# A change to a kernel

A Trainium2 kernel in raw Bass. Each change is traced through the code before it is run; then its result is given, and at the end why.

## The inputs

The reference program's inputs, by name, type and shape:

~~~text
x: float32 [16, 256, 512]
ctx_1024: float32 [16, 256, 512]
L0_attn_norm_w: float32 [512]
L0_attn_Wq: float32 [512, 512]
L0_attn_Wk: float32 [512, 512]
L0_attn_Wv: float32 [512, 512]
L0_attn_Wbeta: float32 [8, 512]
L0_attn_bbeta: float32 [8]
L0_attn_Wig: float32 [8, 512]
L0_attn_big: float32 [8]
L0_attn_Wog: float32 [8, 512]
L0_attn_bog: float32 [8]
L0_attn_Wout: float32 [512, 512]
L0_attn_bout: float32 [512]
L0_ffn_gamma: float32 [512]
L0_ffn_beta: float32 [512]
L0_ffn_gate_w: float32 [8, 512]
L0_ffn_w1: float32 [8, 512, 2048]
L0_ffn_b1: float32 [8, 2048]
L0_ffn_w2: float32 [8, 2048, 512]
L0_ffn_b2: float32 [8, 512]
~~~

## The kernel

This version passes the check below. Parts that the changes do not touch are left out, as marked.

~~~python
import math
from contextlib import ExitStack
import numpy as np
import concourse.bass as bass
from concourse import mybir
F32 = mybir.dt.float32
F32R = mybir.dt.float32r
ALU = mybir.AluOpType
ACT = mybir.ActivationFunctionType
P = 128
B, L, D = 16, 256, 512
NH, DH = 8, 64
HALF = DH // 2
NT = L // P
KC = D // P
WARM_UP = 13
E, F = 8, 2048
NM = 4
FC = F // P
SC = 4
# ... lines 21 to 27 stand in the diff
DECAY, THETA = 0.9, 10000.0
SBUF_FROM = 16512
class Step:
    def __init__(self, n, i=None, stride=1):
        self.n, self.i, self.stride = n, i, stride
    def __add__(self, k):
        return Step(self.n + k, self.i, self.stride)
    def __sub__(self, k):
        return self + (-k)
    def within(self, count):
        return 0 <= self.n < count
    def after(self, per, done=0):
        at = self.n * per + done
        return at if self.i is None else self.i * (self.stride * per) + at
    def pair(self, per, done=0):
        at = self.n // 2 * per + done
        return at if self.i is None else self.i * per + at
    @property
    def index(self):
        return self.after(1)
    @property
    def odd(self):
        return self.n % 2
# ... lines 51 to 54 left out
def decoder_layer(nc, x, xT, ctx_in, norm_w, wqT, wkT, wvT, wgT, bg,
                  woutT, bout, gamma, beta, w1, b1, w2, b2, rope, decay, out):
    with ExitStack() as scope:
        layer_program(nc, scope, x, xT, ctx_in, norm_w, (wqT, wkT, wvT), wgT, bg,
                      woutT, bout, gamma, beta, w1, b1, w2, b2, rope, decay, out)
def layer_program(nc, scope, x, xT, ctx_in, norm_w, wT, wgT, bg, woutT, bout, gamma, beta, w1, b1, w2, b2,
                  rope, decay, out):
    f_dram = nc.dram_tensor("f_dram", [2, NH * L], F32, kind="Internal").ap()
    rms_dram = nc.dram_tensor("rms_dram", [2, L], F32, kind="Internal").ap()
# ... lines 64 to 74 left out
    def bank(name, cols=512):
        return scope.enter_context(nc.psum_tensor(name, [P, cols], F32))
    def sem(name):
        return scope.enter_context(nc.semaphore(name))
    wqkv_hi = sb("wqkv_hi", [P, KC, 3 * D], F32R)
    wqkv_lo = sb("wqkv_lo", [P, KC, 3 * D], F32R)
    wg_parts = sb("wg_parts", [P, KC, LOW_ROW + NG], F32R)
    wg_hi, wg_lo = wg_parts[:, :, 0:NG], wg_parts[:, :, LOW_ROW:]
# ... lines 83 to 85 left out
    rope_sb = sb("rope_sb", [P, NT, 2 * DH])
    rope_x = sb("rope_x", [P, NT, 2 * DH])
    sums = sb("sums", [P, 2, P], F32R)
    ident = sb("ident", [P, P])
# ... lines 90 to 96 left out
    xT_parts = [sb(f"xT_parts{p}", [P, 2, KC, L], F32R) for p in range(2)]
    xT_hi, xT_lo = [w[:, 0] for w in xT_parts], [w[:, 1] for w in xT_parts]
    xT_raw = sb("xT_raw", [P, KC, L])
    gates = sb("gates", [NG, L])
    gates_sum = sb("gates_sum", [NG, L])
    squares = sb("squares", [P, D])
    rms_rows = sb("rms_rows", [NG, L])
    f_all = sb("f_all", [P, NH, DW])
    decays = sb("decays", [P, NH, DW])
# ... lines 106 to 108 left out
    qkT = sb("qkT", [P, 2, KC, L])
    qT, kT = qkT[:, 0], qkT[:, 1]
    probs = sb("probs", [P, 4, DW])
    yT_hi = sb("yT_hi", [P, KC, L], F32R)
    yT_lo = sb("yT_lo", [P, KC, L], F32R)
# ... lines 114 to 116 left out
    wg_raw = sb("wg_raw", [P, KC, NG])
    normw = sb("normw", [P, KC])
    gate_bias = sb("gate_bias", [NG, 1])
# ... lines 120 to 128 left out
    rms = sb("rms", [P, 2, NT])
    g_tok = sb("g_tok", [P, NT, NH])
    o_tok = sb("o_tok", [P, 2, NT, NH])
    stats = sb("stats_a", [P, NT, 6])
    mean_var = [sb(f"mean_var{n}", [P, NT, 2]) for n in range(2)]
    rstd = sb("rstd", [P, NT])
    shift = sb("shift", [P, NT])
    w_raw = [rot[:, 0:NT, :].rearrange("p j n -> p (j n)").rearrange("p (k n) -> p k n", n=D),
             rot[:, NT:2 * NT, :].rearrange("p j n -> p (j n)").rearrange("p (k n) -> p k n", n=D),
             decays[:].rearrange("p h c -> p (h c)")[:, 0:KC * D].rearrange("p (k n) -> p k n", n=D)]
    wout_raw = over("wout_raw", [P, KC, D], F32, home["ctx_parts"])
    turn = [bank(f"turn{n}") for n in range(2)]
    qk_ps = bank("qk_ps", 1024)
    v_ps = bank("v_ps")
    s_ps = bank("s_ps")
    y_ps = bank("y_ps")
    gate_ps = bank("gate_ps")
# ... lines 146 to 151 stand in the diff
    rms_stored, rms_in, rope_scaled = sem("rms_stored"), sem("rms_in"), sem("rope_scaled")
    xb_done, xT_in = sem("xb_done"), sem("xT_in")
    xT_hi_done, xT_lo_done = sem("xT_hi_done"), sem("xT_lo_done")
    gates_ps, gates_done = sem("gates_ps"), sem("gates_done")
    gates_low_out, gates_added, gates_summed, wg_zero = sem("gates_low_out"), sem("gates_added"), sem("gates_summed"), sem("wg_zero")
    gates_turned, gates_tok = sem("gates_turned"), sem("gates_tok")
    f_stored, f_in, f_cleared, decay_done = sem("f_stored"), sem("f_in"), sem("f_cleared"), sem("decay_done")
    v_mm, qk_mm, v_done, rope_done = sem("v_mm"), sem("qk_mm"), sem("v_done"), sem("rope_done")
    rot_done, qo_done = sem("rot_done"), sem("qo_done")
    qk_turned, qkT_done = sem("qk_turned"), sem("qkT_done")
    s_mm, probs_done = sem("s_mm"), sem("probs_done")
    y_mm, y_hi_done, y_lo_done = sem("y_mm"), sem("y_hi_done"), sem("y_lo_done")
    out_mm, res_done, stats_done = sem("out_mm"), sem("res_done"), sem("stats_done")
    mean_done = [sem(f"mean_done{n}") for n in range(2)]
    eps_scaled, var_eps = sem("eps_scaled"), sem("var_eps")
    minus_mean, rstd_done, shift_done = sem("minus_mean"), sem("rstd_done"), sem("shift_done")
    ctx_squared, mem_mm = sem("ctx_squared"), sem("mem_mm")
# ... lines 169 to 174 left out
    def score_banks(b):
        return (s_ps, gate_ps) if b.n == B - 1 and b.i is None else turn
# ... lines 177 to 227 left out
    up_ps = [v_ps, gate_ps]
# ... lines 229 to 245 left out
    e_res_done, out_done, out_stored = sem("res_done_b"), sem("out_done"), sem("out_stored")
    def late(e, c):
        return e.i is None and e.n == E - 1 and c >= FC - CS
    def hidden_parts(e, c):
        if late(e, c):
            return w1_hi[0][:, c % CS, :], w1_lo[0][:, c % CS, :]
        return hid_hi[c % 2][:], hid_lo[c % 2][:]
    def slab(e, s):
        return (e + s // SC), s % SC
    with nc.Block() as block:
        @block.sync
        def _(sp):
            def load_x(b):
                if b.n >= 2:
                    sp.wait_ge(xb_done, (b - 2).after(1, 1))
                sp.dma_start(x_sb[b.odd][:], x[b.index].rearrange("(j p) d -> p j d", p=P)).then_inc(x_in[b.odd], 16)
            def load_xT(b):
# ... lines 263 to 275 stand in the diff
                    sp.dma_start(rms_dram[b.odd, j * P:(j + 1) * P].rearrange("(p a) -> p a", a=1), rms[:, b.odd, j:j + 1])\
                        .then_inc(rms_stored, 16)
            def spread_rms(b):
                sp.wait_ge(rms_stored, (b - 1).after(32, 32))
                sp.dma_start(rms_rows[:], rms_dram[b.odd].partition_broadcast(NG)).then_inc(rms_in, 16)
            def spread_f(b):
                sp.wait_ge(gates_done, b.after(1, 1))
                sp.dma_start(f_dram[b.odd].rearrange("(h t) -> h t", h=NH), gates[0:NH, :]).then_inc(f_stored, 16)
                sp.wait_ge(f_stored, b.after(16, 16))
# ... lines 285 to 293 stand in the diff
            sp.dma_start(bout_all[:, 0, :], bout.partition_broadcast(P)).then_inc(tables_in, 16)
            sp.dma_start(wout_raw[:], woutT.rearrange("(k p) n -> p k n", p=P)).then_inc(w_in[3], 16)
            spread_f(Step(0))
            sp.dma_start(gamma_sb[:], gamma).then_inc(e_const_in, 16)
            sp.dma_start(beta_sb[:], beta).then_inc(e_const_in, 16)
            sp.dma_start(b1_cols[:], b1).then_inc(e_const_in, 16)
            def body(b):
                if (b + 1).within(B):
                    store_rms(b + 1)
                    spread_rms(b + 1)
                if (b + 2).within(B):
                    load_x(b + 2)
                    load_xT(b + 2)
                if b.within(B):
                    if b.n >= 2:
                        sp.wait_ge(u_done, (b - 2).after(NT, NT))
                    sp.dma_start(c_sb[b.odd][:], ctx_in[b.index].rearrange("(j p) d -> p j d", p=P)).then_inc(ctx_loaded[b.odd], 16)
# ... lines 311 to 368 left out
            sp.wait_ge(decay_done, last.after(NH, NH))
# ... lines 370 to 383 left out
        def _(act):
            def square_x(b):
                act.wait_ge(x_in[b.odd], b.pair(16, 16))
                if b.n >= 1:
                    act.wait_ge(rms_pre, (b - 1).after(1, 1))
                    act.wait_ge(sumsq_done, (b - 1).after(NT, NT))
                for j in range(NT):
                    if j >= 1:
                        act.wait_ge(sumsq_done, b.after(NT, j))
                    act.activation(squares[:], x_sb[b.odd][:, j, :], ACT.Square, scale=float(D) ** -0.5,
                                   accum_out=sumsq[:, j:j + 1]).then_inc(sumsq_done, 1)
            def x_high(b):
                act.wait_ge(xT_in, b.after(16, 16))
                if b.n >= 2:
                    act.wait_ge(qk_mm, (b - 2).after(NT, NT))
                act.activation(xT_hi[b.odd], xT_raw[:], ACT.Copy).then_inc(xT_hi_done, 1)
            def scale_rope(b):
                act.wait_ge(rms_done, b.after(1, 1))
# ... lines 402 to 421 stand in the diff
                    else:
                        act.activation(wout_hi[:, k, :], wout_raw[:, k, :], ACT.Copy).then_inc(w_hi, 1)
            def y_high(b, c):
                act.wait_ge(y_mm, b.after(KC, c + 1))
                if b.n >= 1 and c == 0:
                    act.wait_ge(out_mm, (b - 1).after(NT, NT))
                act.activation(yT_hi[:, c, :], value_bank(b, c)[:, 0:L], ACT.Copy).then_inc(y_hi_done, 1)
            def gate_low(b):
                act.wait_ge(gates_ps, b.after(1, 1))
                if b.n >= 1:
                    act.wait_ge(gates_done, (b - 1).after(1, 1))
                act.activation(gates_sum[:], gate_ps[LOW_ROW:LOW_ROW + NG, 0:L], ACT.Copy).then_inc(gates_low_out, 1)
            def gate(b):
                act.wait_ge(gates_summed, b.after(1, 1))
                if b.n >= 1:
                    act.wait_ge(f_stored, (b - 1).after(16, 16))
                    act.wait_ge(decay_done, (b - 1).after(NH, NH))
                    act.wait_ge(gates_turned, (b - 1).after(1, 1))
                act.activation(gates[:], gates_sum[:], ACT.Sigmoid, bias=gate_bias[:]).then_inc(gates_done, 1)
            def keep_qkT(b, j):
                if b.n >= 1 and j == 0:
                    act.wait_ge(s_mm, (b - 1).after(NH, NH))
                for n, dst in enumerate((qT, kT)):
                    act.wait_ge(qk_turned, b.after(2 * NT, 2 * j + n + 1))
                    act.activation(dst[:, :, j * P:(j + 1) * P], turn[n][:].rearrange("p (k t) -> p k t", k=KC),
                                   ACT.Copy).then_inc(qkT_done, 1)
# ... lines 448 to 454 stand in the diff
                act.wait_ge(ctx_squared, b.after(NT, NT))
                if b.n == 0:
                    act.wait_ge(w_lo, W_OUT)
                act.activation(ctx_hi, c_sb[b.odd][:], ACT.Copy).then_inc(ctx_hi_done, 1)
            def grow_memory(b):
                for j in range(NT):
                    act.wait_ge(mem_mm, b.after(NT, j + 1))
                    if j == 0:
                        act.wait_ge(ctx_lo_done, b.after(1, 1))
                    act.activation(c_sb[b.odd][:, j, :], memory(b)[j], ACT.Identity, bias=one[:],
                                   scale=grow[:, j:j + 1]).then_inc(mem_grown, 1)
            def scale_x2(b):
                act.wait_ge(shift_done, b.after(1, 1))
                for j in range(NT):
                    act.activation(res[:, j, :], res[:, j, :], ACT.Identity, bias=shift[:, j:j + 1],
                                   scale=rstd[:, j:j + 1]).then_inc(x2_done, 1)
            def body(b):
                if (b - 1).within(B) and b.n <= B - 1:
                    keep_qkT(b - 1, 1)
                if (b + 1).within(B) and b.n >= 0:
                    x_high(b + 1)
                    square_x(b + 1)
                if b.n == 0:
                    weights_high(3)
                if b.n == B:
                    expert_normalize(Step(0), 0)
# ... lines 481 to 486 stand in the diff
                    if b.n == B and c == 0:
                        token_high(Step(0), 2)
# ... lines 489 to 508 stand in the diff
                if (b - 1).within(B):
# ... lines 510 to 519 stand in the diff
                if e.i is None and e.n == 0 and s < 2:
                    act.wait_ge(qk_mm, NT * B)
                else:
                    act.wait_ge(up_mm, e.after(FC, CS * (s - 1)))
                act.activation(w1_hi[s % 2][:], w1_raw[s % 2][:], ACT.Copy).then_inc(w1_hi_done, 1)
            def split_w2(e, s):
                e, s = slab(e, s)
                act.wait_ge(w2_in[s % 2], e.after(16 * SC // 2, 16 * (s // 2 + 1)))
                if e.i is None and e.n == 0 and s < 2:
                    if s == 1:
                        act.wait_ge(out_mm, NT * B)
                else:
                    act.wait_ge(down_mm, e.after(FC, CS * (s - 1)))
                act.activation(w2_hi[s % 2][:], w2_raw[s % 2][:], ACT.Copy).then_inc(w2_hi_done, 1)
            def token_high(e, k):
                act.wait_ge(xn_turned, e.after(KC, k + 1))
                act.activation(turn[k % 2][:], turn[k % 2][:], ACT.Identity, bias=beta_sb[:, k:k + 1],
# ... lines 537 to 539 left out
            def expert_normalize(e, n):
# ... lines 541 to 544 left out
                elif n == 0:
# ... lines 546 to 571 left out
        def _(pool):
            pool.memset(ident[:], 0.0).then_inc(ident_zero, 1)
# ... lines 574 to 581 left out
            pool.memset(wg_parts[:, :, NG:LOW_ROW].bitcast(F32), 0.0).then_inc(wg_zero, 1)
            pool.wait_ge(ident_zero, 9)
            pool.affine_select(out=ident[:], in_=ident[:], compare_op=ALU.not_equal, fill=1.0, base=0,
# ... lines 585 to 587 left out
            pool.affine_select(out=diag[:, P:DW], in_=diag[:, P:DW], compare_op=ALU.not_equal, fill=1.0, base=0,
                               pattern=[[-1, L]], channel_multiplier=1).then_inc(ident_made, 1)
            def rms_scale(b):
# ... lines 591 to 596 left out
                scale = rms[:, b.odd, :]
                pool.tensor_tensor(scale, sumsq[:], rms_eps[:], ALU.add).then_inc(rms_pre, 1)
                pool.wait_ge(rms_pre, b.after(1, 1))
                pool.tensor_tensor(scale, scale, minus_half[:], ALU.pow).then_inc(rms_done, 1)
# ... lines 601 to 614 left out
                pool.tensor_tensor(shift[:], mean_var[1][:, :, 0], minus_one[:, 0:NT], ALU.mult).then_inc(minus_mean, 1)
                pool.wait_ge(rstd_done, b.after(1, 1))
                pool.wait_ge(minus_mean, b.after(1, 1))
                pool.tensor_tensor(shift[:], shift[:], rstd[:], ALU.mult).then_inc(shift_done, 1)
            def context_low(b):
                pool.wait_ge(ctx_hi_done, b.after(1, 1))
                if b.n >= 1:
                    pool.wait_ge(mem_mm, (b - 1).after(NT, NT))
                pool.tensor_tensor(ctx_lo, c_sb[b.odd][:], ctx_hi.bitcast(F32), ALU.subtract).then_inc(ctx_lo_done, 1)
            def rotate(b, j):
                pool.wait_ge(rope_done, b.after(NT, j + 1))
                a = rot_a[j]
                pool.tensor_tensor(a, a, rot_b[j], ALU.add).then_inc(rot_done, 1)
                pool.wait_ge(rot_done, b.after(NT, j + 1))
                q = rot_a[j][:, 0:D].rearrange("p (h d) -> p h d", h=NH)
                o = o_tok[:, b.odd, j, :].unsqueeze(2).broadcast_to([P, NH, DH])
                pool.tensor_tensor(q, q, o, ALU.mult).then_inc(qo_done, 1)
# ... lines 632 to 638 stand in the diff
            def body(b):
                if (b + 1).within(B):
                    if b.n == -1:
                        x_low(b + 1)
                    rms_scale(b + 1)
                    if b.n >= 0:
                        x_low(b + 1)
                if (b - 2).within(B):
# ... lines 647 to 661 stand in the diff
                    first_w1_low()
            def expert_scale(e, n):
                pool.wait_ge(e_mean_done[n], e.after(NM, NM))
                pool.tensor_tensor(e_rstd[n][:], e_mean_var[n][:, :, 1], e_ln_eps[:], ALU.add).then_inc(e_var_eps[n], 1)
                pool.tensor_tensor(e_shift[n][:], e_mean_var[n][:, :, 0], minus_one[:], ALU.mult).then_inc(e_minus_mean[n], 1)
                pool.wait_ge(e_var_eps[n], e.after(1, 1))
                pool.tensor_tensor(e_rstd[n][:], e_rstd[n][:], e_minus_half[:], ALU.pow).then_inc(e_rstd_done[n], 1)
                pool.wait_ge(e_minus_mean[n], e.after(1, 1))
                pool.wait_ge(e_rstd_done[n], e.after(1, 1))
                pool.tensor_tensor(e_shift[n][:], e_shift[n][:], e_rstd[n][:], ALU.mult).then_inc(e_shift_done[n], 1)
            def add_b2(e):
                pool.wait_ge(x2_in, e.after(16, 16))
                pool.wait_ge(b2_in, e.after(16, 16))
                pool.wait_ge(xn_done, e.after(NM, NM))
                if e.n >= 1:
                    pool.wait_ge(e_res_done, e.after(NM, 0))
                else:
                    pool.wait_ge(u_done, NT * B)
                pool.tensor_tensor(x2b[:], x2[:], b2_all[:].broadcast_to([P, NM, D]), ALU.add).then_inc(x2b_half, 1)
# ... lines 681 to 718 left out
        def _(dve):
# ... lines 720 to 724 left out
            def weights_low(n, ks=range(KC)):
                for k in ks:
                    dve.wait_ge(w_hi, KC + (1, 2, 0, 3)[n] * KC + k + 1)
                    if n < 3:
                        cols = slice(n * D, (n + 1) * D)
                        dve.scalar_tensor_tensor(out=wqkv_lo[:, k, cols], in0=w_raw[n][:, k, :], scalar=normw[:, k:k + 1],
                                                 in1=wqkv_hi[:, k, cols].bitcast(F32), op0=ALU.mult,
                                                 op1=ALU.subtract).then_inc(w_lo, 1)
                    else:
                        dve.tensor_tensor(wout_lo[:, k, :], wout_raw[:, k, :], wout_hi[:, k, :].bitcast(F32),
                                          ALU.subtract).then_inc(w_lo, 1)
            def sum_gates(b):
                dve.wait_ge(gates_low_out, b.after(1, 1))
                dve.tensor_tensor(gates_sum[:], gate_ps[0:NG, 0:L], gates_sum[:], ALU.add).then_inc(gates_added, 1)
                dve.wait_ge(gates_added, b.after(1, 1))
                if b.n == 0:
                    dve.tensor_tensor(gates_sum[:], gate_ps[0:NG, L:2 * L], gates_sum[:], ALU.mult).then_inc(gates_summed, 1)
# ... lines 742 to 744 left out
            def token_gates(b):
# ... lines 746 to 750 left out
                tok = gate_ps[:, L:L + NT * NG].rearrange("p (j g) -> p j g", g=NG)
                for j in range(NT):
                    dve.tensor_scalar(g_tok[:, j, :], tok[:, j, NH:2 * NH], rms[:, b.odd, j:j + 1], float(DH) ** -0.5,
                                      ALU.mult, ALU.mult).then_inc(gates_tok, 1)
                dve.tensor_copy(o_tok[:, b.odd], tok[:, :, 2 * NH:NG]).then_inc(gates_tok, 1)
# ... lines 756 to 760 left out
            def scan(b, n):
                dve.wait_ge(f_cleared, b.after(1, 1))
                if b.n >= 1:
                    dve.wait_ge(probs_done, (b - 1).after(NH, n + 1))
                dve.tensor_tensor_scan(decays[:, n, :], f_all[:, n, :], diag[:], 0.0, ALU.mult, ALU.add).then_inc(decay_done, 1)
            def gate_v(b, j):
# ... lines 767 to 770 left out
                dve.tensor_tensor(v_sb[b.odd][:, j, :].rearrange("p (h d) -> p h d", h=NH),
                                  v_ps[:].rearrange("p (h d) -> p h d", h=NH),
                                  g_tok[:, j, :].unsqueeze(2).broadcast_to([P, NH, DH]), ALU.mult).then_inc(v_done, 1)
            def rope_parts(b, j):
# ... lines 775 to 781 left out
                def table(lo, hi):
                    return rope_x[:, j:j + 1, lo:hi].broadcast_to([P, 2 * NH, hi - lo])
                dve.tensor_tensor(a, src, table(0, DH), ALU.mult)
                dve.tensor_tensor(s[:, :, 0:HALF], src[:, :, HALF:DH], table(DH, DH + HALF), ALU.mult)
                dve.tensor_tensor(s[:, :, HALF:DH], src[:, :, 0:HALF], table(DH + HALF, 2 * DH), ALU.mult).then_inc(rope_done, 1)
            def weigh(b, n):
                dve.wait_ge(s_mm, b.after(NH, n + 1))
                dve.wait_ge(decay_done, b.after(NH, n + 1))
                if n >= 4:
                    dve.wait_ge(y_mm, b.after(KC, (n - 4) // 2 + 1))
                elif b.n >= 1:
                    dve.wait_ge(y_mm, (b - 1).after(KC, (n + 4) // 2 + 1))
                dve.tensor_tensor(probs[:, n % 4, :], score_banks(b)[n % 2][:, 0:DW], decays[:, n, :], ALU.mult).then_inc(probs_done, 1)
            def y_low(b, c):
                dve.wait_ge(y_hi_done, b.after(KC, c + 1))
                dve.tensor_tensor(yT_lo[:, c, :], value_bank(b, c)[:, 0:L], yT_hi[:, c, :].bitcast(F32),
# ... lines 798 to 805 left out
            def norm_stats(b, n):
# ... lines 807 to 809 left out
                elif n == 1 and b.n >= 1:
# ... lines 811 to 825 left out
            def body(b):
# ... lines 827 to 829 left out
                for n in range(NH):
# ... lines 831 to 835 left out
                    if (b - 1).within(B) and n % 2 == 0:
                        weigh(b - 1, n)
                        weigh(b - 1, n + 1)
                    if b.within(B) and n == 2:
                        token_gates(b)
                        gate_v(b, 0)
                    if (b - 1).within(B) and b.n != B and n in (3, 5, 7):
                        y_low(b - 1, (n - 3) // 2)
                    if b.n == B:
                        first_tokens(n)
                    if b.n == 0 and n == 0:
                        dve.wait_ge(w_lo, W_OF[1])
                    if b.within(B) and n == 3:
                        rope_parts(b, 0)
                        if b.n == 0:
                            gate_v(b, 1)
                            rope_parts(b, 1)
# ... lines 853 to 861 stand in the diff
                if b.within(B) and b.n != 0:
# ... lines 863 to 868 stand in the diff
                    sum_gates(b + 1)
                if (b - 1).within(B):
                    add_residual(b - 1)
                    if b.n == B:
                        split_hidden(Step(0), 0)
                    norm_stats(b - 1, 0)
# ... lines 875 to 887 stand in the diff
                if n == 0:
                    dve.wait_ge(x2_in, e.after(16, 16))
                for m in range(NM):
                    if n == 1:
                        dve.wait_ge(e_res_done, e.after(NM, m + 1))
                    dve.bn_stats(e_stats[n][:, m, :], src[:, m, :]).then_inc(e_stats_done[n], 1)
                dve.wait_ge(e_stats_done[n], e.after(NM, NM))
                dve.memset(moment[:], 0.0)
                for m in range(NM):
                    dve.bn_aggr(e_mean_var[n][:, m, :], e_stats[n][:, m, :]).then_inc(e_mean_done[n], 1)
            def token_low(e, k):
                dve.wait_ge(xnT_hi_done, e.after(KC, k + 1))
                dve.tensor_tensor(xnT_lo[e.odd][:, k, :], turn[k % 2][:], xnT_hi[e.odd][:, k, :].bitcast(F32), ALU.subtract)\
                    .then_inc(xnT_lo_done, 1)
            def split_hidden(e, c):
                dve.wait_ge(gelu_done, e.after(FC, c + 1))
# ... lines 904 to 952 left out
            finish(Step(E - 1))
        @block.tensor
        def _(pe):
            pe.wait_ge(ident_made, 1)
            for _ in range(WARM_UP):
                pe.matmul(gate_ps[:, 0:P], ident[:], ident[:], start=True, stop=True)
            def gate_products(b):
                if b.n == 0:
                    pe.wait_ge(w_lo, W_GATES)
                    pe.wait_ge(wg_zero, 1)
                else:
                    pe.wait_ge(gates_tok, (b - 1).after(NT + 1, NT + 1))
                pe.wait_ge(xT_lo_done, b.after(1, 1))
                pe.matmul(gate_ps[0:LOW_ROW + NG, 0:L], wg_parts[:, 0, :], xT_hi[b.odd][:, 0, :], start=True, stop=False)
                for k in range(KC):
                    pe.matmul(gate_ps[0:NG, 0:L], wg_hi[:, k, :], xT_lo[b.odd][:, k, :], start=False, stop=False)
# ... lines 969 to 979 stand in the diff
                for j in range(NT):
                    mm = pe.matmul(gate_ps[:, L + j * NG:L + (j + 1) * NG], gates[:, j * P:(j + 1) * P],
# ... lines 982 to 987 stand in the diff
                    if b.n >= 1:
# ... lines 989 to 994 stand in the diff
                    pe.wait_ge(rope_done, b.after(NT, 1))
                if b.n == 0 and k == 0 and j == 0:
                    pe.wait_ge(w_lo, W_OF[n])
                tok = slice(j * P, (j + 1) * P)
                mm = exact_product(pe, dst, xT_hi[b.odd][:, k, tok], xT_lo[b.odd][:, k, tok],
                                   wqkv_hi[:, k, n * D:(n + 1) * D], wqkv_lo[:, k, n * D:(n + 1) * D],
                                   k == 0, k == KC - 1)
                if k == KC - 1 and n == 2:
                    mm.then_inc(v_mm, 1)
                if k == KC - 1 and n == 1:
                    mm.then_inc(qk_mm, 1)
            def turn_qk(b, j):
                    pe.wait_ge(qo_done, b.after(NT, j + 1))
                    for n in range(2):
                        if j == 1:
                            pe.wait_ge(qkT_done, b.after(2 * NT, n + 1))
                        elif b.n >= 1:
                            pe.wait_ge(probs_done, (b - 1).after(NH, NH))
                        else:
                            pe.wait_ge(ident_made, 3)
                        for k in range(KC):
                            mm = pe.transpose(turn[n][:, k * P:(k + 1) * P],
                                              rot_a[j][:, n * D + k * P:n * D + (k + 1) * P], ident[:])
                        mm.then_inc(qk_turned, 1)
            def scores(b, c):
                if c == 0:
                    pe.wait_ge(qkT_done, b.after(2 * NT, 2 * NT))
                if c >= 1:
                    pe.wait_ge(probs_done, b.after(NH, 2 * c))
                elif b.n == B - 1 and b.i is None:
                    pe.wait_ge(res_done, (b - 1).after(NT, NT))
                    pe.wait_ge(gates_tok, b.after(NT + 1, NT + 1))
                halves = (slice(0, DH), slice(DH, 2 * DH))
                for rows, bank in zip(halves, score_banks(b)):
                    pe.matmul(bank[:, 0:P], kT[rows, c, P:L], qT[rows, c, P:L], start=True, stop=True)
                for rows, bank in zip(halves, score_banks(b)):
                    pe.matmul(bank[:, P:DW], kT[rows, c, 0:P], qT[rows, c, 0:L], start=True, stop=True).then_inc(s_mm, 1)
            def weighted_values(b, c):
# ... lines 1033 to 1035 left out
                elif c >= 2:
                    pe.wait_ge(y_lo_done, b.after(KC, c - 1))
                elif c == 0 and b.n >= 1:
                    pe.wait_ge(res_done, (b - 1).after(NT, NT))
                y = value_bank(b, c)
                v = v_sb[b.odd]
                pe.wait_ge(probs_done, b.after(NH, 2 * c + 2))
                for n in (2 * c, 2 * c + 1):
                    rows = slice(n % 2 * DH, (n % 2 + 1) * DH)
                    pe.matmul(y[rows, 0:L], v[:, 0, n * DH:(n + 1) * DH], probs[:, n % 4, P:DW],
                              start=True, stop=False)
                for n in (2 * c, 2 * c + 1):
                    rows = slice(n % 2 * DH, (n % 2 + 1) * DH)
                    mm = pe.matmul(y[rows, P:L], v[:, 1, n * DH:(n + 1) * DH], probs[:, n % 4, 0:P],
                                   start=False, stop=True)
                mm.then_inc(y_mm, 1)
            def slot(b, n):
                if b.within(B):
# ... lines 1054 to 1060 stand in the diff
                elif b.n == B:
                    up(Step(0), 0, n - KC)
                if (b - 1).within(B) and b.n != B and n in (2, 4, 6):
                    weighted_values(b - 1, n // 2 - 1)
                if b.within(B):
# ... lines 1066 to 1073 stand in the diff
                if b.n == 0:
                    pe.wait_ge(w_lo, W_OUT)
                for j in range(NT):
                    if j == 0 and b.n == B - 1 and b.i is None:
                        pe.wait_ge(probs_done, b.after(NH, NH))
                    elif j == 0:
                        pe.wait_ge(y_lo_done, b.after(KC, KC - 1))
                    for k in range(KC):
                        if j == 0:
                            pe.wait_ge(y_lo_done, b.after(KC, k + 1))
                        tok = slice(j * P, (j + 1) * P)
                        mm = exact_product(pe, out_banks(b)[j][:], yT_hi[:, k, tok], yT_lo[:, k, tok],
                                           wout_hi[:, k, :], wout_lo[:, k, :], k == 0, k == KC - 1)
                    mm.then_inc(out_mm, 1)
            def cross_memory(b):
                if b.n == 0:
                    pe.wait_ge(sums_made, 1)
                pe.wait_ge(ctx_lo_done, b.after(1, 1))
                if (b + 1).within(B):
                    pe.wait_ge(rope_done, (b + 1).after(NT, NT))
# ... lines 1094 to 1100 left out
            def body(b):
                for n in range(NH):
# ... lines 1103 to 1105 left out
                if b.within(B):
                    turn_qk(b, 0)
# ... lines 1108 to 1113 left out
                if b.n == B - 1:
                    turn_qk(b, 1)
            def turn_tokens(e, k):
# ... lines 1117 to 1120 left out
                for m in range(NM):
                    mm = pe.transpose(turn[k % 2][:, m * P:(m + 1) * P], xn[:, m, k * P:(k + 1) * P], ident[:])
                mm.then_inc(xn_turned, 1)
            def up(e, c, k):
                s = c // CS
                if k == 0:
# ... lines 1127 to 1130 left out
                    elif c == 0:
                        pe.wait_ge(v_done, NT * B)
                    else:
                        pe.wait_ge(probs_done, NH * B)
# ... lines 1135 to 1137 left out
                mm = exact_product(pe, up_ps[c % 2][:], w1_hi[s % 2][:, k, cols], w1_lo[s % 2][:, k, cols],
                                   xnT_hi[e.odd][:, k, :], xnT_lo[e.odd][:, k, :], k == 0, k == KC - 1)
                if k == KC - 1:
                    mm.then_inc(up_mm, 1)
# ... lines 1142 to 1146 left out
            def down(e, c):
# ... lines 1148 to 1150 left out
                for m in range(NM):
                    if c == 0 and e.n >= 1:
                        pe.wait_ge(e_res_done, e.after(NM, m + 1 - NM))
                    elif c == 0 and m < NT:
                        pe.wait_ge(res_done, NT * (B - 1) + m + 1)
                    elif c == 0:
                        pe.wait_ge(mem_grown, NT * (B - 1))
                    mm = down_share(e, c, m)
                mm.then_inc(down_mm, 1)
            def down_tiles(e):
                pe.wait_ge(w2_lo_done, e.after(SC, SC))
                for m in range(NM):
                    for c in range(FC - CS, FC):
                        if m == 0:
                            pe.wait_ge(hid_lo_done, e.after(FC, c + 1))
                        mm = down_share(e, c, m)
                    mm.then_inc(tile_mm, 1)
# ... lines 1168 to 1183 left out
def rope_tables():
    half = np.arange(HALF, dtype=np.float32) / np.float32(HALF)
    inv_freq = np.float32(1.0) / np.float32(THETA) ** half
    angles = np.arange(L, dtype=np.float32)[:, None] * inv_freq[None, :]
# ... lines 1188 to 1195 left out
def kernel(**inputs):
# ... lines 1197 to 1206 left out
    arrays = {
# ... lines 1208 to 1210 left out
        "bg": np.concatenate([arr(a + n) for n in ("bbeta", "big", "bog")]).reshape(NG, 1), "woutT": turned(a + "Wout"), "bout": arr(a + "bout"),
        "gamma": columns(f + "gamma"), "beta": columns(f + "beta"), "w1": arr(f + "w1"), "b1": columns(f + "b1"),
        "w2": arr(f + "w2"), "b2": arr(f + "b2"), "rope": rope_tables(), "decay": decay_tables(),
# ... lines 1214 to 1217 left out
    out = nc.dram_tensor("out_0", (B, L, D), F32, kind="ExternalOutput").ap()
# ... lines 1219 to 1221 left out
~~~

## The check

Each version is built for the chip and then run in the instruction-level simulator with its race detector on. The run must end, and the outputs must be finite and agree with the reference within bounds. A version can fail by a data race, a semaphore race, a deadlock, NaN or inf, wrong values, a read of memory that it has not written, or a refusal by the build. The simulator fills memory that was never written with NaN and refuses most reads of bytes that still belong to an earlier tile.

## Change 1, to the kernel above

~~~diff
--- before.py
+++ after.py
@@ -21,7 +21,7 @@
 CS = FC // SC
 SLAB = F // SC
 NG = 3 * NH
-SCANS = {3: (0, 1), 5: (2, 3, 4, 5), 7: (6, 7)}
+SCANS = {3: (0, 1), 5: (2, 3, 4), 7: (5, 6, 7)}
 LOW_ROW = 32
 DW = P + L
 RMS_EPS, LN_EPS = 1e-6, 1e-5
@@ -146,6 +146,7 @@
     x_in = [sem(f"x_in{p}") for p in range(2)]
     ctx_loaded = [sem(f"ctx_loaded{p}") for p in range(2)]
     w_in, tables_in, const_in = [sem(f"w_in{n}") for n in range(4)], sem("tables_in"), sem("const_in")
+    rope_in = sem("rope_in")
     ident_zero, ident_made, sums_made = sem("ident_zero"), sem("ident_made"), sem("sums_made")
     w_hi, w_lo = sem("w_hi"), sem("w_lo")
     sumsq_done, rms_pre, rms_done = sem("sumsq_done"), sem("rms_pre"), sem("rms_done")
@@ -263,13 +264,12 @@
                 if b.n >= 1:
                     sp.wait_ge(xT_lo_done, (b - 1).after(1, 1))
                 sp.dma_start(xT_raw[:], xT[b.index].rearrange("(k p) t -> p k t", p=P)).then_inc(xT_in, 16)
+            def load_w(n):
+                sp.dma_start(w_raw[n], wT[n].rearrange("(k p) n -> p k n", p=P)).then_inc(w_in[n], 16)
+            load_xT(Step(0))
             sp.dma_start(normw[:], norm_w).then_inc(const_in, 16)
-            load_xT(Step(0))
-            load_x(Step(0))
             sp.dma_start(wg_raw[:], wgT.rearrange("(k p) n -> p k n", p=P)).then_inc(const_in, 16)
             sp.dma_start(gate_bias[:], bg).then_inc(const_in, 16)
-            def load_w(n):
-                sp.dma_start(w_raw[n], wT[n].rearrange("(k p) n -> p k n", p=P)).then_inc(w_in[n], 16)
             def store_rms(b):
                 sp.wait_ge(rms_done, b.after(1, 1))
                 for j in range(NT):
@@ -285,9 +285,11 @@
                 rows = f_dram[b.odd].rearrange("(h t) -> h t", h=NH)
                 sp.dma_start(f_all[:, :, P:DW], rows.partition_broadcast(P)).then_inc(f_in, 16)
                 sp.dma_start(f_all[:, :, 0:P], rows[:, P:L].partition_broadcast(P)).then_inc(f_in, 16)
-            for n in (2, 0, 1):
-                load_w(n)
-            sp.dma_start(rope_sb[:], rope.rearrange("(j p) c -> p j c", p=P)).then_inc(tables_in, 16)
+            load_w(2)
+            load_x(Step(0))
+            load_w(0)
+            sp.dma_start(rope_sb[:], rope.rearrange("(j p) c -> p j c", p=P)).then_inc(rope_in, 16)
+            load_w(1)
             sp.dma_start(memory_raw[:], decay).then_inc(tables_in, 16)
             load_xT(Step(1))
             load_x(Step(1))
@@ -402,20 +404,19 @@
                 if b.n >= 1:
                     act.wait_ge(rope_done, (b - 1).after(NT, NT))
                 else:
-                    act.wait_ge(tables_in, 16 * 3)
+                    act.wait_ge(rope_in, 16)
                 for j in range(NT):
                     act.activation(rope_x[:, j, :], rope_sb[:, j, :], ACT.Copy,
                                    scale=rms[:, b.odd, j:j + 1]).then_inc(rope_scaled, 1)
             act.wait_ge(ident_zero, 9)
             act.activation(warm[:], one[:], ACT.Sigmoid)
             x_high(Step(0))
-            square_x(Step(0))
             act.wait_ge(const_in, 16 * CONSTS)
             for k in range(KC):
                 act.activation(wg_hi[:, k, :], wg_raw[:, k, :], ACT.Copy, scale=normw[:, k:k + 1]).then_inc(w_hi, 1)
-            def weights_high(n):
+            def weights_high(n, ks=range(KC)):
                 act.wait_ge(w_in[n], 16)
-                for k in range(KC):
+                for k in ks:
                     if n < 3:
                         act.activation(wqkv_hi[:, k, n * D:(n + 1) * D], w_raw[n][:, k, :], ACT.Copy,
                                        scale=normw[:, k:k + 1]).then_inc(w_hi, 1)
@@ -448,7 +449,7 @@
             def square_ctx(b):
                 act.wait_ge(ctx_loaded[b.odd], b.pair(16, 16))
                 if b.n == 0:
-                    act.wait_ge(tables_in, 16 * 3)
+                    act.wait_ge(tables_in, 16 * 2)
                 for j in range(NT):
                     c = c_sb[b.odd][:, j, :]
                     act.activation(c, c, ACT.Square, scale=shrink[:, j:j + 1]).then_inc(ctx_squared, 1)
@@ -481,6 +482,8 @@
                     act.wait_ge(e_const_in, 16 * 3)
                     token_high(Step(0), 0)
                     token_high(Step(0), 1)
+                if 1 <= b.n <= B - 1:
+                    square_ctx(b - 1)
                 for c in range(KC):
                     if (b - 1).within(B):
                         y_high(b - 1, c)
@@ -489,20 +492,24 @@
                         token_high(Step(0), 3)
                     if b.n == B and c == 2:
                         split_w2(Step(0), 0)
+                    if 1 <= b.n <= B - 1 and c == 0:
+                        scale_rope(b)
                     if (b - 2).within(B) and b.n <= B and c == 0:
                         scale_x2(b - 2)
                 if b.n == -1:
                     weights_high(2)
+                    square_x(b + 1)
+                    weights_high(0)
                 if b.within(B):
                     keep_qkT(b, 0)
                 if (b + 1).within(B):
                     gate_low(b + 1)
                 if b.n == -1:
-                    weights_high(0)
+                    weights_high(1, range(0, 2))
                 if (b + 1).within(B):
                     gate(b + 1)
                 if b.n == -1:
-                    weights_high(1)
+                    weights_high(1, range(2, KC))
                     scale_rope(b + 1)
                 if b.n == B - 1:
                     split_w1(Step(0), 0)
@@ -510,10 +517,8 @@
                     grow_memory(b - 1)
                 if b.n == B - 1:
                     keep_qkT(b, 1)
-                if b.within(B):
+                if b.n == B - 1:
                     square_ctx(b)
-                if b.n >= 0 and (b + 1).within(B):
-                    scale_rope(b + 1)
             def split_w1(e, s):
                 e, s = slab(e, s)
                 act.wait_ge(w1_in[s % 2], e.after(16 * SC // 2, 16 * (s // 2 + 1)))
@@ -632,7 +637,7 @@
             def residual(b):
                 pool.wait_ge(x_in[b.odd], b.pair(16, 16))
                 if b.n == 0:
-                    pool.wait_ge(tables_in, 16 * 3)
+                    pool.wait_ge(tables_in, 16 * 2)
                 if b.n >= 2:
                     pool.wait_ge(res_done, (b - 2).after(NT, NT))
                 pool.tensor_tensor(xb[b.odd][:], x_sb[b.odd][:], bout_all[:].broadcast_to([P, NT, D]), ALU.add).then_inc(xb_done, 1)
@@ -647,15 +652,16 @@
                     norm_scale(b - 2)
                 if (b - 1).within(B):
                     context_low(b - 1)
+                if b.n == 1:
+                    residual(b)
                 if b.n == B:
                     split_w2(Step(0), 0)
                 if b.within(B):
                     rotate(b, 0)
+                    rotate(b, 1)
                 if b.n == 0:
                     residual(b)
-                if b.within(B):
-                    rotate(b, 1)
-                if (b + 1).within(B) and b.n >= 0:
+                elif (b + 1).within(B) and b.n >= 1:
                     residual(b + 1)
                 if b.n == B - 1:
                     expert_scale(Step(0), 0)
@@ -853,9 +859,9 @@
                         clear_f(b)
                     if b.within(B):
                         for m in SCANS.get(n, ()):
-                            if b.n != 0 or m < NH // 2:
+                            if b.n != 0 or m < 2:
                                 scan(b, m)
-                    if b.within(B) and n == 5 and b.n != 0:
+                    if b.within(B) and n == 6 and b.n != 0:
                         gate_v(b, 1)
                 if (b - 1).within(B):
                     y_low(b - 1, KC - 1)
@@ -863,6 +869,7 @@
                     rope_parts(b, 1)
                 if b.n == -1:
                     weights_low(2)
+                    weights_low(0)
                 if b.n == B - 1:
                     expert_stats(Step(0), 0)
                 if (b + 1).within(B):
@@ -875,13 +882,12 @@
                 if b.n == B:
                     split_hidden(Step(0), 1)
                 if b.n == 0:
-                    for m in range(NH // 2, NH):
+                    for m in range(2, NH):
                         scan(b, m)
                     weights_low(3)
                 if b.n == -1:
-                    weights_low(0)
                     weights_low(1)
-                    dve.wait_ge(tables_in, 16 * 3)
+                    dve.wait_ge(tables_in, 16 * 2)
                     dve.tensor_copy(sums[:].rearrange("p a t -> p (a t)"), memory_raw[:, 0:2 * P]).then_inc(sums_made, 1)
             def expert_stats(e, n):
                 src = (x2, e_res)[n]
@@ -969,11 +975,13 @@
                 for k in range(1, KC):
                     mm = pe.matmul(gate_ps[0:LOW_ROW + NG, 0:L], wg_parts[:, k, :], xT_hi[b.odd][:, k, :],
                                    start=False, stop=k == KC - 1)
-                if b.n == 0:
-                    pe.wait_ge(rms_done, 1)
-                    for j in range(NT):
-                        mm = pe.matmul(gate_ps[0:NG, L + j * P:L + (j + 1) * P], rms[:, 0, j:j + 1].broadcast_to([P, NG]),
-                                       ident[:], start=True, stop=True)
+                if b.n >= 1:
+                    mm.then_inc(gates_ps, 1)
+            def first_rms():
+                pe.wait_ge(rms_done, 1)
+                for j in range(NT):
+                    mm = pe.matmul(gate_ps[0:NG, L + j * P:L + (j + 1) * P], rms[:, 0, j:j + 1].broadcast_to([P, NG]),
+                                   ident[:], start=True, stop=True)
                 mm.then_inc(gates_ps, 1)
             def turn_gates(b):
                 pe.wait_ge(gates_done, b.after(1, 1))
@@ -982,6 +990,8 @@
                                    ident[0:NG, 0:NG], start=True, stop=True)
                 mm.then_inc(gates_turned, 1)
             def project_share(b, g):
+                if b.n == 0 and g == KC:
+                    first_rms()
                 j, n, k = g // (3 * KC), (2, 0, 1)[g // KC % 3], g % KC
                 dst = v_ps[:] if n == 2 else qk_ps[:, n * D:(n + 1) * D]
                 if k == 0 and n == 2 and j == 0:
@@ -989,6 +999,8 @@
                         pe.wait_ge(v_done, (b - 1).after(NT, NT))
                 elif k == 0 and n == 2:
                     pe.wait_ge(v_done, b.after(NT, 1))
+                elif k == 0 and n == 0 and j == 0 and b.n == 1:
+                    pe.wait_ge(rope_done, (b - 1).after(NT, NT))
                 elif k == 0 and n == 0 and j == 0 and b.n >= 2:
                     pe.wait_ge(mem_grown, (b - 2).after(NT, NT))
                 elif k == 0 and n == 0 and j == 1:
@@ -1054,7 +1066,9 @@
                     project_share(b, 3 * n)
                     project_share(b, 3 * n + 1)
                 late_turn = b.n <= B - 1
-                if (b - 1).within(B) and (n % 2 == 0 and not (late_turn and n == 0) or late_turn and n == 1):
+                if (b - 1).within(B) and late_turn and b.n == 1 and n == 1:
+                    turn_qk(b - 1, 1)
+                elif (b - 1).within(B) and (n % 2 == 0 and not (late_turn and n == 0) or late_turn and n == 1):
                     scores(b - 1, n // 2)
                 if b.n == B and n < KC:
                     turn_tokens(Step(0), n)
@@ -1066,8 +1080,10 @@
                     project_share(b, 3 * n + 2)
                     if n == 2:
                         turn_gates(b)
-                if (b - 1).within(B) and late_turn and n == 0:
+                if (b - 1).within(B) and late_turn and b.n >= 2 and n == 0:
                     turn_qk(b - 1, 1)
+                if b.n == 1 and n == 1:
+                    scores(b - 1, 0)
                 if (b - 1).within(B) and (n == NH - 1 or b.n == B and n % 2 == 1):
                     weighted_values(b - 1, n // 2)
             def project_out(b):
~~~

### Trace

1. Hunks in order.
- `SCANS`: scan 5 goes from n=5 to n=7.
- New semaphore `rope_in`; `tables_in` loses one DMA.
- SP: xT load first, x between weight loads, `rope_sb` counted on `rope_in`.
- ACT: `scale_rope(0)` waits `rope_in`; `square_x(0)` moves behind `weights_high(2)`; `weights_high` gains `ks`.
- ACT: `tables_in` waits drop to 32; `square_ctx(b-1)` moves to the head of body b; `scale_rope(b)` moves into body b after `y_high(b-1, 0)`; `weights_high(0)` and part of 1 move earlier.
- Pool: `residual(1)` goes to body 1; `rotate(b,1)` follows `rotate(b,0)` directly.
- DVE: for b=0 scans 2 to 7 are deferred; `gate_v(b,1)` moves to n=6; `weights_low(0)` precedes `sum_gates(0)`.
- PE: `first_rms()` is split out of `gate_products(0)`; a new `rope_done` wait for b=1; `turn_qk(0,1)` and `scores(0,0)` move to slot 1.

2. DMA counts. `tables_in` now receives `memory_raw` and `bout_all`, so 32 in total. The printed waits are `16 * 2` in `square_ctx`, `residual` and the `sums` copy. Waiting for the complete sum of both avoids the partial-count trap. `rope_in` has one DMA and one wait of 16, and `scale_rope` is the printed reader of `rope_sb`. Moving `load_x(Step(0))` adds no wait on SP. `CONSTS` is unprinted, but the same DMAs feed `const_in`.

3. Does the weight order still match `w_hi`? `weights_low` waits `KC + (1, 2, 0, 3)[n] * KC + k + 1`, so the order must be wg, 2, 0, 1, 3. ACT does wg (4), 2 (8), 0 (12), 1 with k 0..1 (14), 1 with k 2..3 (16), then 3 in body 0 (20). It matches. DVE adds to `w_lo` in order 2, 0, 1, 3 as before, so `W_OF` keeps its meaning.

4. Start-up deadlock? ACT order: `x_high(0)`, wg, `weights_high(2)`, `square_x(0)`, `weights_high(0)`, `gate_low(0)`, half of 1, `gate(0)`, rest of 1, `scale_rope(0)`.
DVE: low 2, low 0, `sum_gates(0)`, low 1.
PE slot 0 does g=0..2, which needs only `W_OF[2]`; slot 1 does g=3, then g=4 calls `first_rms()` ahead of the `W_OF[0]` wait. `rms_done` 1 comes from Pool's `rms_scale(0)`, fed by `square_x(0)`, which waits on no PE work. Then `gates_ps`=1 frees `gate_low(0)`, `sum_gates(0)` and `gate(0)`. PE g=8 in slot 2 waits `W_OF[1]`, which needs low 1 and hence `gate(0)`, already released at g=4. The chain ends.

5. `gates_ps` count and the gate bank. For b=0 only `first_rms` increments; for b>=1 `if b.n >= 1:` increments in `gate_products`, giving b+1, the value `gate_low(b)` waits for. `first_rms` uses `start=True` in gate_ps columns 256..511. The accumulation in columns 0..255 is finished by then on PE, whose matmuls complete in order, and the Trainium skill's PSUM page says that such a start clears bits, not data. No other engine reads gate_ps before `gates_ps`, whose increment sits on the last matmul. Between them PE writes v_ps only. No bank conflict.

6. Scans. For b=0, n=3 runs m=0,1; n=5 and n=7 run none; the later loop runs 2..7, giving eight increments in order. `gate(1)` waits `decay_done` 8; DVE first passes `sum_gates(1)`, fed by `gate_low(1)`, which ACT issues before `gate(1)`. No cycle. For b>=1, scan 4 at n=5 waits `probs_done` 5 of b-1, from `weigh` at n=4; scans 5..7 at n=7 wait for 6..8, from n=4 and n=6. All are behind DVE's own earlier work, so no scan waits on later work.

7. `gate_v(b,1)` at n=6 comes after `weigh(b-1,6)` and `weigh(b-1,7)`. These need `scores(b-1,3)` in PE slot 6. Does PE stop before it for `v_done(b,2)`? The printed waits in slots 4 to 6 are `v_done` 1 (g=12) and `rope_done` 1 (g=16), both from DVE n=2 and n=3. The next v_ps write, g=0 of b+1, waits `v_done` for NT. v_ps stays safe.

8. qk_ps in body 1. The old `turn_qk(0,1)` in slot 0 implied through `qo_done` that `rope_parts(0,1)` had read qk_ps. Now g=4 of b=1 precedes that turn. Could it overwrite? The added `pe.wait_ge(rope_done, (b - 1).after(NT, NT))` demands 2 before g=4. That wait closes the hazard.
Slot 1 then runs project 3, 4, `turn_qk(0,1)`, project 5, `scores(0,0)`. The `elif` is not entered, so scores are issued once; slot 2 continues with c=1, then `weighted_values(0,0)`. `scores` waits `qkT_done` 4, from `keep_qkT(0,1)` at the head of ACT body 1. The turn banks are thus evacuated before they are rewritten.

9. `square_ctx(b-1)` at the head of ACT body b. Does it overwrite ctx_hi while PE reads it for b-2? `grow_memory(b-2)` sits at the end of ACT body b-1 and waits `mem_mm` for all of b-2, so ACT has already seen those matmuls finish. `context_low(b-2)` finished before them through `ctx_lo_done`.
For b=15 both `square_ctx(14)` at the head and `square_ctx(15)` at the end run, the latter after `grow_memory(14)`. Each b from 0 to 15 runs once.
`square_ctx(0)` in body 1 waits `W_OUT`; DVE reaches `weights_low(3)` at the end of body 0 from w_hi of `weights_high(3)`, which ACT issued in body 0. No cycle.

10. `scale_rope(b)` after `y_high(b-1,0)`. The latter needs `y_mm` from slot 2, whose probs come from DVE n=0. DVE first needs the new table at n=3, in `rope_parts(b,0)`; PE first needs `rope_done` of b in slot 5. No cycle. rope_x is free by the wait on `rope_done` of b-1. rms of parity b is rewritten by `rms_scale(b+2)`, whose sums come from `square_x(b+2)` in ACT body b+1, queued after `scale_rope(b)`; its other waits are in left-out lines. For b=0 the call ends body -1; for 1..15 it runs once each.

11. Pool. `residual` runs 0 (body 0), 1 and 2 (body 1), then b+1, so `xb_done` counts in order. Body 0: `rotate(0,1)` waits `rope_done` 2, which DVE gives in body 0, and `load_x(2)` waits for `residual(0)` after it. `square_x(2)` is only in ACT body 1. In body 1, `residual(1)` follows `context_low(0)`, which needs ACT's `square_ctx(0)`; that needs ctx 0, loaded in SP body 0. `load_x(3)` then waits `xb_done` 2. `residual(2)` waits `res_done` of block 0, after rotate(1,0..1), as the new order allows: those depend on DVE body 1. No loop. x_sb[1] is read by `square_x(1)` before `rms_scale(1)`, which Pool ran before `residual(1)`.

12. Weighing. No fault remains in the printed lines. The riskiest new access is PE's g=4 write of qk_ps for b=1 ahead of `turn_qk(0,1)`, closed by the added `rope_done` wait. What remains open is a stale wait such as `tables_in` 48 in left-out lines. The forecast is that the version will pass.

Verdict before the run: it passes the check (chance of passing: 86 in 100).

### Result

The version passed the check.

## Why change 1 passed

A near version failed with a data race:

~~~text
PsumBankConflict: PSUM bank conflict (core 0): PE WRITE(qk_ps) and the earlier DVE READ(qk_ps) both use PSUM bank 2, partitions 0-31, and nothing orders them: the earlier instruction is DVE instruction #30 and engine PE is only synchronized with DVE instructions through #27.
Prior Instruction I-2221 : DVE TensorTensor out=[dt.float32@rot_72_set+3104:[[4096, 128], [64, 16], [1, 32]]] in=[dt.float32@qk_ps_set:[[1024, 128], [64, 16], [1, 32]], dt.float32@rope_x_56_set+224:[[256, 128], [0, 16], [1, 32]]] op=AluOpType.mult  update:S[rope_done]++1
[cut]
~~~

From that version to this one:

~~~diff
--- before.py
+++ after.py
@@ -1000,4 +1000,6 @@
                 elif k == 0 and n == 2:
                     pe.wait_ge(v_done, b.after(NT, 1))
+                elif k == 0 and n == 0 and j == 0 and b.n == 1:
+                    pe.wait_ge(rope_done, (b - 1).after(NT, NT))
                 elif k == 0 and n == 0 and j == 0 and b.n >= 2:
                     pe.wait_ge(mem_grown, (b - 2).after(NT, NT))
~~~

The change moves `turn_qk(b - 1, 1)` for b=1 from slot 0 to slot 1, behind `project_share(b, 3 * n + 1)`. In slot 1 that call is g=4, the first write of qk_ps columns 0 to 511 for block 1. The earlier turn waited `qo_done`, so DVE's `rope_parts(0, 1)` had finished reading qk_ps. `mem_grown` is awaited only from `b.n >= 2`, so at b=1 this order now rests on the added `pe.wait_ge(rope_done, (b - 1).after(NT, NT))`, which demands 2.

The near version lacks only that wait. Its message names a PE write of qk_ps in bank 2 against I-2221, a DVE multiply reading qk_ps and carrying `rope_done` ++. The shape is the third multiply of `rope_parts`. PE was synchronized through DVE #27 and the read is #30. Likely #27 is `gate_v(0, 1)`, covered by `v_done`, since the three multiplies of `rope_parts(0, 1)` follow it.

The deciding rule comes from the message: two engines in one PSUM bank and quadrant must be ordered. The Trainium skill's page on PSUM agrees and says that hardware does not arbitrate, so the near version would be unsafe on a chip too (not run). For b=2 to 15 the turn stays in slot 0 and still supplies the order.

The trace in hindsight. The forecast was right. Step 8 decided it: it found that g=4 of block 1 now precedes the turn that had implied the order, and closed it with the added wait for `rope_done` 2. The near version's message confirms that hazard.

Recounted against the code: `w_hi` 4, 8, 12, 14, 16, 20; `tables_in` 32; eight scans in order; g=4 in slot 1, g=8 in slot 2, g=12 in slot 4, g=16 in slot 5. Step 1 is false on one point: `scores(0, 0)` already ran in slot 1 before the change, so it only moves within that slot, from before g=5 to behind it. Step 7's list of printed waits in slots 4 to 6 is incomplete: `scores` and `weighted_values` also wait there, for `probs_done` 4 and 6 and `y_lo_done` 1 of block b-1, which DVE gives by n=4, so its conclusion stands.

`CONSTS` in step 2, part of the rms order in step 10 and the stale `tables_in` 48 raised in step 12 rested on left-out lines; the pass settles them for the simulator only.

To carry over. When a PE instruction that carried a wait moves behind a later write on the same queue, list what that wait implied for the PSUM banks written in between, and for the one trip that takes another branch check that a wait of its own covers the last reader.
